# A change to a kernel

A Trainium2 kernel in Tile. Each change is traced through the code before it is run; then its result is given, and at the end why.

## The inputs

From the reference program:

~~~python
kernel_name = 'mk_adj_preln_d4_adj_256_4adb9f'
~~~

The reference program's inputs, by name, type and shape:

~~~text
x: float32 [128, 64, 256]
adj: float32 [64, 64]
L0_gnn_W1: float32 [512, 256]
L0_gnn_b1: float32 [512]
L0_gnn_g1: float32 [512]
L0_gnn_be1: float32 [512]
L0_gnn_W2: float32 [256, 512]
L0_gnn_b2: float32 [256]
L0_gnn_g2: float32 [256]
L0_gnn_be2: float32 [256]
L1_gnn_W1: float32 [256, 128]
L1_gnn_b1: float32 [128]
L1_gnn_W2: float32 [128, 256]
L1_gnn_b2: float32 [256]
L2_gnn_Wg0: float32 [256, 256]
L2_gnn_bg0: float32 [256]
L2_gnn_Wg1: float32 [256, 256]
L2_gnn_bg1: float32 [256]
L2_gnn_Wih: float32 [4, 1024, 256]
L2_gnn_Whh: float32 [4, 1024, 256]
L2_gnn_bih: float32 [4, 1024]
L2_gnn_bhh: float32 [4, 1024]
L3_gnn_W_lin: float32 [256, 256]
L3_gnn_W_val: float32 [256, 256]
L3_gnn_a: float32 [4, 64]
L3_gnn_W_out: float32 [256, 256]
L3_gnn_src: int32 [512]
L3_gnn_dst: int32 [512]
~~~

## The kernel

This version passes the check below. Parts that the changes do not touch are left out, as marked.

~~~python
from contextlib import ExitStack
import concourse.bass as bass
import concourse.tile as tile
from concourse import mybir
from concourse.masks import make_identity
from concourse._compat import with_exitstack
F32 = mybir.dt.float32
I32 = mybir.dt.int32
AF = mybir.ActivationFunctionType
ALU = mybir.AluOpType
AX = mybir.AxisListType
PSUM = bass.MemoryType.PSUM
# ... lines 13 to 18 left out
class Ops:
# ... lines 20 to 30 left out
    def ts(self, o, a, s1, op0, s2=None, op1=None):
        if op1 is None:
# ... lines 33 to 35 left out
    def stt(self, o, a, s, b, op0, op1, acc=None):
        if acc is None:
# ... lines 38 to 52 left out
class Eig:
    def __init__(self, tc, ctx, k):
        self.tc, self.nc, self.k = tc, tc.nc, k
        self.o = Ops(tc.nc)
        self.pool = ctx.enter_context(tc.tile_pool(name="eig", bufs=1))
        self.ps = ctx.enter_context(tc.tile_pool(name="eigps", bufs=2, space=PSUM))
        self.tiles = {}
# ... lines 60 to 65 left out
    def psum(self, n):
        return self.ps.tile([64, n], F32, name="eps")
# ... lines 68 to 75 left out
    def rsqrt(self, out, name, h):
        o = self.o
        t = self.root2(name, h)
        o.recip(out, t)
        o.ts(out, out, 2.0, ALU.mult)
# ... lines 81 to 99 left out
        self.P = t("P", 1)
# ... lines 101 to 127 left out
    def tridiagonal(self, S):
# ... lines 129 to 134 left out
        E = t("E", 64)
# ... lines 136 to 173 left out
        X = self.mm(ident[:, 62:63].to_broadcast([64, 64]), A)
        o.copy(E[:, 62:63], X[:, 63:64])
        dc = t("dc", 1)
        self.col_of(dc[:], A)
        D = t("D", 64)
        self.row_of(D[:], dc[:])
        return D, E, QT
    def split(self, D, E):
# ... lines 182 to 263 left out
        dc, ec = t("dc", 1), t("ec", 1)
        self.col_of(dc[:], d[:])
        self.col_of(ec[:], ez[:])
        DE = t("DE", 2, 16)
        for x, col in ((0, dc), (1, ec)):
# ... lines 269 to 280 left out
    def leaves_begin(self, DE, n):
# ... lines 282 to 306 left out
        H = t("H", 16, 8)
# ... lines 308 to 313 left out
    def sweep(self):
# ... lines 315 to 356 left out
        M, MR, NM = s16("M"), s16("MR"), s16("NM")
        o.ts(msk[:], J16, ln[:], ALU.is_ge, isq[:], ALU.mult)
        o.stt(M[:], J16, m[:], msk[:], ALU.is_lt, ALU.mult)
        o.ts(x[:], m[:], -1.0, ALU.add)
        o.stt(MR[:], J16, x[:], msk[:], ALU.is_lt, ALU.mult)
        o.ts(NM[:], M[:], -1.0, ALU.mult, 1.0, ALU.add)
# ... lines 363 to 403 left out
        o.cp(S[:, 0:15], M[:, 0:15], H[:, 0:15, 0])
        o.cp(C[:, 0:15], M[:, 0:15], H[:, 0:15, 1])
# ... lines 406 to 428 left out
        self.rsqrt(rn[:], "q_n", h[:])
# ... lines 430 to 450 left out
        o.cp(d[:, 1:16], M[:, 0:15], nd[:, 0:15])
# ... lines 452 to 497 left out
    def merge(self, QT, lam, w, rho, N):
# ... lines 499 to 501 left out
        same = self.SAME[:] if N == 32 else self.ones[:]
        s1 = lambda x: t("m_" + x, 1)
        s64 = lambda x: t("m_" + x, 64)
        DR, lt, eq, P = s64("DR"), s64("lt"), s64("eq"), s64("P")
# ... lines 506 to 514 left out
        X = t("X", N, 4)
# ... lines 516 to 540 left out
        CUR, NP, NN = t("CUR", 4), t("NP", 3), t("NN", 3)
# ... lines 542 to 546 left out
        for j in range(1, N):
            qc, dc, zc = (CUR[:, i:i + 1] for i in range(3))
# ... lines 549 to 551 left out
            o.sub(dt[:], dn, dc)
# ... lines 553 to 567 left out
            o.stt(NP[:, 1:2], dc, c2[:], a[:], ALU.mult, ALU.add)
            o.ts(a[:], dc, s2[:], ALU.mult)
# ... lines 570 to 582 left out
        D, Zr, F = R3[:, 0, :], R3[:, 1, :], R3[:, 2, :]
# ... lines 584 to 668 left out
        self.rsqrt(rr[:], "m_v", xx[:])
# ... lines 670 to 676 left out
    def vectors(self, S, U, UT):
        o, t = self.o, self.t
        D, E, QhT = self.tridiagonal(S)
# ... lines 680 to 686 left out
        o.copy(U, self.mm(GT[:], Z[:])[:])
        o.copy(UT, self.mm(Z[:], GT[:])[:])
GRID = 64
class Ordered:
    def __init__(self, owner, engine):
        self.owner, self.engine, self.last, self.hold = owner, engine, None, None
    def __getattr__(self, name):
        method = getattr(self.engine, name)
        def call(*a, **kw):
            i = method(*a, **kw)
            behind = self.last if self.owner.ordered else self.hold
            if behind is not None:
                self.owner.tc.add_manual_dep(i.ins, behind.ins.name, mybir.DependencyInfo(
                    mybir.DependencyClass.NoSync, mybir.DependencyReason.DATA), reason="issue order")
            if self.hold is None:
# ... lines 702 to 714 left out
        self.at = None
class Plan:
# ... lines 717 to 720 left out
    def place(self, x, at):
        x.at = at
        self.free[x.engine] = at + x.busy
        self.steps.append(x)
        if x.bank is not None:
            self.opened.append(x.bank)
    def start(self, x):
        needs, at = list(x.needs), self.free[x.engine]
        if x.bank is not None and len(self.opened) >= self.banks:
            needs += self.opened[-self.banks]
        for y in needs:
            if y.at is None:
# ... lines 733 to 735 left out
    def fill(self, engine, until):
        while True:
            best = None
            for x in self.queue[engine][:12]:
                at = self.start(x)
                if at is not None and at + x.busy <= until + self.slack[engine] and (best is None or at < best[0]):
                    best = at, x
            if best is None:
# ... lines 744 to 764 left out
class Fast:
    def __init__(self, tc, ctx, k):
        self.tc, self.nc, self.k = tc, k.nc, k
        self.o = Ops(k.nc)
        self.pool = ctx.enter_context(tc.tile_pool(name="fast", bufs=1))
        self.rows = ctx.enter_context(tc.tile_pool(name="fastr", bufs=3))
        self.ps = ctx.enter_context(tc.tile_pool(name="fastps", bufs=2, space=PSUM))
        self.psv = ctx.enter_context(tc.tile_pool(name="fastvps", bufs=1, space=PSUM))
        self.tiles = {}
# ... lines 774 to 777 left out
    def mm(self, *terms, p=64, n=64):
        ps = self.ps.tile([p, n], F32, name="fps")
        for i, (a, b) in enumerate(terms):
            self.nc.tensor.matmul(ps[:], a, b, start=i == 0, stop=i == len(terms) - 1)
        return ps
    def act(self, out, a, f, **kw):
        return self.nc.scalar.activation(out, a, f, **kw)
# ... lines 785 to 795 left out
        self.P = t("P", 64, 1)
# ... lines 797 to 820 left out
        X = self.X0 = t("X0", 128, 64)
# ... lines 822 to 826 left out
    def tridiagonal(self, S, made, plan):
# ... lines 828 to 840 left out
        def keep(name, a, b):
            now[name] = self.mm((a, b))
        d = go("T", lambda: keep("p", S, self.JR[:]), [made], 0.3, 0.5)
        d = go("V", lambda: o.copy(m[:], now["p"][:]), [d], 0.15, 0.28)
        d = go("T", lambda: keep("p", self.JR[:], m[:]), [d], 0.3, 0.5)
        rest = go("V", lambda: o.copy(A[:], now["p"][:]), [d], 0.15, 0.28)
        d = go("T", lambda: keep("p", bc(ident[:64, 63:64]), A[:]), [rest], 0.3, 0.5)
        def first():
            x = now["x"] = self.rows.tile([64, 65], F32, name="f_x", bufs=4)
# ... lines 850 to 857 left out
    def householder(self, c, now, go, row, h, rest, scalars, square):
# ... lines 859 to 866 left out
        def zy():
            now["zp"] = self.ps.tile([64, 64], F32, name="fps")
            nc.tensor.matmul(now["zp"][:, 0:c], bc(ident[0:c, c - 1:c], c), A[0:c, 0:c], start=True, stop=True)
            now["yp"] = self.ps.tile([64, 64], F32, name="fps")
# ... lines 871 to 874 left out
        def row_uk():
            nc.sync.dma_start(V[c:c + 1, 0:c], now["x"][0:1, 0:c])
            now["uk"] = self.rows.tile([64, 64], F32, name="f_uk")
            self.act(now["uk"][:, 0:c], x(0, c), AF.Copy, scale=KAP[:, c:c + 1])
# ... lines 879 to 884 left out
        def outer():
            uk, v = now["uk"], now["v"]
            p = now["p"] = self.ps.tile([64, 64], F32, name="fps")
            nc.tensor.matmul(p[0:c, 0:c], uk[0:1, 0:c], v[0:1, 0:c], start=True, stop=False)
            nc.tensor.matmul(p[0:c, 0:c], v[0:1, 0:c], uk[0:1, 0:c], start=False, stop=True)
        def row_x():
            now["x"] = self.rows.tile([64, 65], F32, name="f_x", bufs=4)
# ... lines 892 to 915 left out
    def reflectors(self):
# ... lines 917 to 919 left out
        p = self.ps.tile([64, 64], F32, name="fps")
# ... lines 921 to 924 left out
        N, NT, B = t("N0", 64, 64), t("NT0", 64, 64), t("B0", 64, 64)
        o.stt(N[:], self.mm((VT[:], VT[:]))[:], kc[:], self.low[:], ALU.mult, ALU.mult)
        p = self.ps.tile([64, 64], F32, name="fps")
        nc.tensor.transpose(p[:], N[:], ident)
        self.act(NT[:], p[:], AF.Copy)
        self.act(B[:], V[:], AF.Copy, scale=kc[:])
# ... lines 931 to 942 left out
    def scale(self):
# ... lines 944 to 952 left out
        D = t("D", 64, 64)
# ... lines 954 to 985 left out
    def poly(self, X, each):
        o, nc, t = self.o, self.nc, self.t
        PB = t("PB", 128, 33, 64)
        W = t("W", 128, 64)
# ... lines 990 to 1000 left out
    def values(self):
# ... lines 1002 to 1026 left out
        p = self.ps.tile([64, 65], F32, name="fps")
# ... lines 1028 to 1052 left out
    def twisted(self):
# ... lines 1054 to 1057 left out
        M, DR = t("M", 128, 64), t("DR", 128, 2, 64)
        o.ts(M[:], self.DD[:], nl[:], ALU.subtract)
        D, R = DR[:, 0, :], DR[:, 1, :]
        o.copy(D[:, 0:1], M[:, 0:1])
        nc.vector.memset(R[:, 63:64], 0.0)
        for s in range(63):
            o.recip(R[:, s:s + 1], D[:, s:s + 1])
            o.ts(D[:, s + 1:s + 2], R[:, s:s + 1], self.E2[:, s + 1:s + 2], ALU.mult, M[:, s + 1:s + 2], ALU.add)
# ... lines 1066 to 1069 left out
        o.sub(g[:], D[0:64, :], M[0:64, :])
# ... lines 1071 to 1133 left out
    def verdict(self, U):
# ... lines 1135 to 1168 left out
        p = self.mm((U, U))
        o.sub(row[:], p[:], self.k.ident[:64, :64])
        o.mul(row[:], row[:], row[:])
        o.red(x[:], row[:], ALU.max)
        o.ts(c[:], x[:], 2e-5 ** 2, ALU.is_le)
        good(c[:])
        bad, li = t("k_bad", 64, 1), t("k_badi", 64, 1, dt=I32)
        o.ts(bad[:], ok[:], 1.0, ALU.not_equal)
        p = self.mm((self.k.ones[:64, 0:64], bad[:]), n=1)
        o.copy(li[:], p[:])
        return li
    def vectors(self, U, UT):
        o, nc, t = self.o, self.nc, self.t
        self.scale()
        self.reflectors()
        self.values()
        self.twisted()
        ZT = t("ZT", 64, 64)
        p = self.ps.tile([64, 64], F32, name="fps")
        nc.tensor.transpose(p[:], self.zs[:], self.k.ident[:64, :64])
        self.act(ZT[:], p[:], AF.Copy)
        o.copy(U, self.mm((self.GT[:], ZT[:]))[:])
        self.act(UT, self.mm((ZT[:], self.GT[:]))[:], AF.Copy)
        return self.verdict(U)
B, N, D = 128, 64, 256
P = 128
NB = 16
TPB = 4
BT = 512
E = 512
HEADS = 4
NG = 4
LN_EPS = 1e-5
BN_EPS = 1e-5
class Ring:
    def __init__(self, places):
        self.places, self.k = places, 0
    def next(self):
        self.k += 1
        return self.places[(self.k - 1) % len(self.places)]
class Kernel:
    def __init__(self, tc, ctx, io):
        self.tc, self.nc, self.ctx, self.io = tc, Engines(tc), ctx, io
        self.o = Ops(self.nc)
        self.const = ctx.enter_context(tc.tile_pool(name="const", bufs=1))
        self.copies = 0
    def c(self, name, *shape, dt=F32):
        return self.const.tile(list(shape), dt, name=name)
    def mm(self, out, lhsT, rhs, start=True, stop=True):
        self.nc.tensor.matmul(out, lhsT, rhs, start=start, stop=stop)
    def act(self, out, a, f, **kw):
        self.nc.scalar.activation(out, a, f, **kw)
    def move(self, out, a):
        self.copies += 1
        if self.copies % 2:
            self.o.copy(out, a)
        else:
            self.act(out, a, AF.Copy)
    def rsqrt(self, pool, out, v, tag):
        o, sh = self.o, list(v.shape)
        y = pool.tile(sh, F32, name=tag + "_y")
        r = pool.tile(sh, F32, name=tag + "_r")
        self.act(y[:], v, AF.Sqrt)
        o.recip(r[:], y[:])
        o.mul(r[:], r[:], v)
        o.add(r[:], r[:], y[:])
        o.recip(r[:], r[:])
        o.ts(out, r[:], 2.0, ALU.mult)
    def begin(self):
        nc, o, io = self.nc, self.o, self.io
        self.ident = self.c("ident", P, P)
        make_identity(nc, self.ident)
        self.ones = self.c("ones", P, P)
        nc.vector.memset(self.ones[:], 1.0)
        self.A, self.AT = self.c("A", N, N), self.c("AT", N, N)
        nc.sync.dma_start(self.A[:], io["adj"])
        nc.sync.dma_start(self.AT[:], io["adj_t"])
        self.X = []
        for i in range(NB):
            self.X.append(self.c(f"X{i}", P, TPB, D))
            self.load_x(i)
# ... lines 1250 to 1264 stand in the diff
        I = self.ident[:N, :N]
        self.I2 = self.c("I2", N, P)
        o.copy(self.I2[:, 0:N], I)
# ... lines 1268 to 1274 stand in the diff
        V = lambda emit, *needs, busy=0.09, ready=0.22: plan.chain("V", emit, needs, busy, ready)
        now = {}
        def keep(name, a, b, p=64):
            now[name] = fast.mm((a, b), p=p)
        came = plan.chain("T", lambda: None, (), 0.0, 3.0)
        d = V(lambda: o.red(rs[:], self.A[:], ALU.add), came)
        d = V(lambda: o.red(cs[:], self.AT[:], ALU.add), came)
        g = V(lambda: o.stt(junk[:], self.A[:], 1.0, I, ALU.mult, ALU.mult, acc=dg[:]), came, busy=0.2, ready=0.3)
        d = V(lambda: o.add(cs[:], cs[:], rs[:]), d)
        d = deg0 = V(lambda: o.sub(deg[:, 0:1], cs[:], dg[:]), d, g)
        d = V(lambda: o.ts(deg[:, 1:2], deg[:, 0:1], 1.0, ALU.add), d)
        m = d = V(lambda: o.ts(dm[:], deg[:], 1e-30, ALU.max), d)
        q = plan.chain("S", lambda: self.act(y[:], dm[:], AF.Sqrt), [d], 0.13, 0.25)
        l = V(lambda: o.add(L[:], self.A[:], self.AT[:]), came)
        l = V(lambda: o.ts(L[:], L[:], -0.5, ALU.mult), l)
        l = V(lambda: o.stt(L[:], I, deg[:, 0:1], L[:], ALU.mult, ALU.add), l, deg0, ready=0.3)
        z = V(lambda: o.ts(pos[:], deg[:, 0:1], 0.0, ALU.is_gt), deg0)
        d = V(lambda: o.recip(r[:], y[:]), q)
        d = V(lambda: o.mul(r[:], r[:], dm[:]), d)
        d = V(lambda: o.add(r[:], r[:], y[:]), d)
        d = V(lambda: o.recip(r[:], r[:]), d)
        d = h = V(lambda: o.ts(di[:], r[:], 2.0, ALU.mult), d)
        d = z = V(lambda: o.mul(di[:, 0:1], di[:, 0:1], pos[:]), d, z)
        d = V(lambda: o.ts(dd[:, 0, :], I, di[:, 0:1], ALU.mult), d, busy=0.15, ready=0.28)
        d = plan.chain("T", lambda: keep("s", L[:], dd[:, 0, :]), [d, l], 0.3, 0.5)
        made = V(lambda: o.ts(self.S[:], now["s"][:], di[:, 0:1], ALU.mult), d, busy=0.15, ready=0.28)
        V = lambda emit, *needs: plan.beside("V", emit, needs, 0.15, 0.3)
        a = V(lambda: o.add(An[:], self.A[:], I), came)
        d = V(lambda: o.ts(dd[:, 1, :], I, di[:, 1:2], ALU.mult), h)
        def hat():
            now["h"] = fast.psv.tile([P, N], F32, name="fvps")
            self.mm(now["h"][:N, :], An[:], dd[:, 1, :])
        def both():
            now["b"] = fast.psv.tile([P, N], F32, name="fvps")
            self.mm(now["b"][:], self.I2[:], Ah[:])
        d = plan.beside("T", hat, [a, d], 0.3, 0.5)
        d = V(lambda: o.ts(Ah[:], now["h"][:N, :], di[:, 1:2], ALU.mult), d)
        d = plan.beside("T", both, [d], 0.3, 0.5)
        d = V(lambda: o.copy(self.BDH[0:64, 0:64], now["b"][0:64, :]), d)
        return made, V(lambda: o.copy(self.BDH[64:128, 64:128], now["b"][64:128, :]), d)
    def eigenvectors(self):
        nc = self.nc
        self.U, self.UT = self.c("U", N, N), self.c("UT", N, N)
        with ExitStack() as ex:
            fast = Fast(self.tc, ex, self)
            fast.constants()
            plan = Plan(dict(T=0.6, S=0.3, V=0.3), 5)
            made, mixes = self.adjacency(fast, plan)
            self.open0(ex)
            self.hidden0(plan, mixes)
            fast.tridiagonal(self.S[:], made, plan)
            nc.ordered = True
            plan.emit()
            nc.ordered = False
# ... lines 1329 to 1345 stand in the diff
        for name, bufs in pools:
# ... lines 1347 to 1369 stand in the diff
        n = len(blocks) * TPB
        st = pool.tile([P, n, 6], F32, name="m_st")
        d, v, y, r, m = (pool.tile([P, n], F32, name="m_" + x) for x in "dvyrm")
        m0, m1, q0, q1 = (st[:, :, x] for x in (1, 4, 2, 5))
        one = lambda k, i, j: ("V", lambda: nc.vector.bn_stats(st[:, TPB * k + j, :], self.X[i][:, j, :]))
        steps = [one(k, i, j) for k, i in enumerate(blocks) for j in range(TPB)]
        steps += [("V", lambda: o.sub(d[:], m0, m1)),
                  ("V", lambda: o.add(v[:], q0, q1)),
                  ("V", lambda: o.add(m[:], m0, m1)),
                  ("V", lambda: o.mul(d[:], d[:], d[:])),
                  ("V", lambda: o.stt(v[:], d[:], D / 4.0, v[:], ALU.mult, ALU.add)),
                  ("V", lambda: o.ts(v[:], v[:], 1.0 / D, ALU.mult, LN_EPS, ALU.add)),
                  ("S", lambda: self.act(y[:], v[:], AF.Sqrt)),
                  ("V", lambda: o.recip(r[:], y[:])),
                  ("V", lambda: o.mul(r[:], r[:], v[:])),
                  ("V", lambda: o.add(r[:], r[:], y[:])),
                  ("V", lambda: o.recip(r[:], r[:])),
                  ("V", lambda: o.ts(r[:], r[:], 2.0, ALU.mult)),
                  ("V", lambda: o.stt(m[:], m[:], -0.5, r[:], ALU.mult, ALU.mult))]
        r, m = (x[:].rearrange("p (i t) -> p i t", t=TPB) for x in (r, m))
        return r, m, steps
    def mix(self, psum, h, bd, out):
        for dc in range(2):
            p = psum.tile([P, BT], F32, name="ps")
            for j in range(TPB):
                self.mm(p[:, j * P:(j + 1) * P], h[:, j, dc * P:(dc + 1) * P], bd[:])
            out(dc, p)
    def weights(self, pool, name, ap):
        K, M = ap.shape
        t = pool.tile([P, K // P, M], F32, name=name)
        self.nc.sync.dma_start(t[:], ap.rearrange("(k p) m -> p k m", p=P))
        return t
    def columns(self, pool, name, ap):
        t = pool.tile([P, ap.shape[0] // P], F32, name=name)
        with self.nc.allow_non_contiguous_dma("a few values"):
            self.nc.sync.dma_start(t[:], ap.rearrange("(k p) -> p k", p=P))
        return t
    def everywhere(self, pool, name, ap):
        t = pool.tile([P, ap.shape[0]], F32, name=name)
        self.nc.sync.dma_start(t[:], ap.partition_broadcast(P))
        return t
    def affine(self, pool, tag, mean, var, b, g, be):
        o, n = self.o, b.shape[1]
        v, sc, sh, y, r = (pool.tile([P, n], F32, name=tag + x) for x in ("_v", "_sc", "_sh", "_y", "_r"))
        return sc, sh, [
            ("V", lambda: o.ts(v[:], var, BN_EPS, ALU.add)),
            ("S", lambda: self.act(y[:], v[:], AF.Sqrt)),
            ("V", lambda: o.recip(r[:], y[:])),
            ("V", lambda: o.mul(r[:], r[:], v[:])),
            ("V", lambda: o.add(r[:], r[:], y[:])),
            ("V", lambda: o.recip(r[:], r[:])),
            ("V", lambda: o.ts(sc[:], r[:], 2.0, ALU.mult)),
            ("V", lambda: o.mul(sc[:], sc[:], g[:])),
            ("V", lambda: o.add(v[:], mean, b[:])),
            ("V", lambda: o.sub(sh[:], b[:], v[:])),
            ("V", lambda: o.mul(sh[:], sh[:], sc[:])),
            ("V", lambda: o.add(sh[:], sh[:], be[:]))]
    def add_transposed(self, psum, i, source, name="pt"):
        for jj in range(0, TPB, 2):
            p = psum.tile([P, 2, D], F32, name=name)
            for j in range(2):
                for dc in range(2):
                    self.nc.tensor.transpose(p[:, j, dc * P:(dc + 1) * P], source(dc, jj + j), self.ident[:])
            x = self.X[i][:, jj:jj + 2, :]
            self.o.add(x, x, p[:])
    def part(self, i, dc):
        q = i % 4
        return self.big[i // 4][:, dc, q * BT:(q + 1) * BT]
    def nodes(self, q):
        return self.big[q][:].rearrange("p c (n b) -> p c n b", b=32)
    def open0(self, ctx):
        io = self.io
        cx, (self.w0, self.p0, self.ps0) = self.stage([("l0w", 1), ("l0", 2), ("l0ps", 5)])
        ctx.enter_context(cx)
        w = self.w0
        self.W0 = self.weights(w, "w0_1", io["L0_gnn_W1_t"]), self.weights(w, "w0_2", io["L0_gnn_W2_t"])
        self.v0 = [self.columns(w, "w0_" + n, io["L0_gnn_" + n]) for n in "b1 g1 be1 b2 g2 be2".split()]
        self.st1 = w.tile([P, 4, NB, 6], F32, name="st1")
        self.sums = w.tile([P, 2, 2, NB], F32, name="sums")
    def hidden(self, i, hc):
        return (self.X[i][:].rearrange("p (c t) d -> p c (t d)", c=2)[:, hc, :] if hc < 2
                else self.part(i, hc - 2))
    def hidden0(self, plan, mixes):
        nc, pool, psum, W1 = self.nc, self.p0, self.ps0, self.W0[0]
        beside, used, banks = plan.beside, {}, []
        for i in range(NB):
            if i % 4 == 0:
# ... lines 1457 to 1459 left out
                for n, (engine, emit) in enumerate(steps):
                    if n < 4 * TPB:
                        d.append(beside("V", emit, [came[n // TPB]] if came else [], 0.36, 0.45))
# ... lines 1463 to 1467 left out
    def hidden_block(self, i, r, m, plan, needs, used):
        nc, pool, psum, W1 = self.nc, self.p0, self.ps0, self.W0[0]
        beside, now = plan.beside, {}
        def relu(j):
            if j == 0:
                now["z"] = pool.tile([P, 4, BT], F32, name="z", bufs=3)
                now["h"] = now["z"][:, 0:2, :].rearrange("p c (t d) -> p (c t) d", d=D)
            self.act(now["h"][:, j, :], self.X[i][:, j, :], AF.Relu, scale=r[:, i % 4, j:j + 1],
                     bias=m[:, i % 4, j:j + 1])
        def mix(dc):
            p = now["m", dc] = psum.tile([P, BT], F32, name="ps")
            for j in range(TPB):
                self.mm(p[:, j * P:(j + 1) * P], now["h"][:, j, dc * P:(dc + 1) * P], self.BDH[:])
        def product(hc, kc):
            if kc == 0:
                now["p", hc] = psum.tile([P, BT], F32, name="ps")
            self.mm(now["p", hc][:], W1[:, kc, hc * P:(hc + 1) * P], now["z"][:, 2 + kc, :], kc == 0, kc == 1)
        h = [beside("S", lambda j=j: relu(j), needs, 0.52, 0.6) for j in range(TPB)]
        mixed = []
        for dc in range(2):
            bank = []
            x = beside("T", lambda dc=dc: mix(dc), h, 0.98, 1.1, bank)
            x = beside("S", lambda dc=dc: self.act(now["z"][:, 2 + dc, :], now["m", dc][:], AF.Copy), [x], 0.55, 0.65)
            bank.append(x)
            mixed.append(x)
        used[i], banks = [], []
        for hc in range(4):
            bank = []
            x = beside("T", lambda hc=hc: product(hc, 0), mixed, 0.86, 0.9, bank)
            x = beside("T", lambda hc=hc: product(hc, 1), [x], 0.86, 1.0)
            used[i].append(x)
            bank.append(beside("V", lambda hc=hc: nc.vector.bn_stats(self.st1[:, hc, i, :], now["p", hc][:]), [x],
                               0.62, 0.7))
            bank.append(beside("S", lambda hc=hc: self.act(self.hidden(i, hc), now["p", hc][:], AF.Copy),
                               [x] + h, 0.55, 0.65))
            banks += bank
        return banks
    def features0(self, plan, made, used):
        nc, o, pool, psum, W2 = self.nc, self.o, self.p0, self.ps0, self.W0[1]
        b1, g1, be1, b2, g2, be2 = self.v0
        beside, w = plan.beside, self.w0
        mv = w.tile([P, 4, 2], F32, name="bn1_mv")
        def sequence(steps, d):
            for engine, emit in steps:
                d = [beside(engine, emit, d, 0.12, 0.25)]
            return d
        flat = lambda x: x.rearrange("p s f -> p (s f)")
        d = [beside("V", lambda j=j: nc.vector.bn_aggr(mv[:, j, :], flat(self.st1[:, j, :, :])), made, 0.5, 0.65)
             for j in range(4)]
        sc1, sh1, steps = self.affine(w, "bn1", mv[:, :, 0], mv[:, :, 1], b1, g1, be1)
        ready = sequence(steps, d)
        st, m0 = w.tile([P, 2, 6], F32, name="bn2_st"), w.tile([P, 2, 2], F32, name="bn2_m")
        less = w.tile([P, 2], F32, name="bn2_less")
        s1, s2 = self.sums[:, 0], self.sums[:, 1]
        shifted, done = [], []
        for i in range(NB):
            now = {}
            def relu(hc, i=i, now=now):
                if hc == 0:
                    now["z"] = pool.tile([P, 4, BT], F32, name="z", bufs=3)
                self.act(now["z"][:, hc, :], self.hidden(i, hc), AF.Relu, scale=sc1[:, hc:hc + 1],
                         bias=sh1[:, hc:hc + 1])
                if hc == 3:
                    self.load_x(i)
            def product(oc, kc, i=i, now=now):
                if kc == 0:
                    now["p", oc] = psum.tile([P, BT], F32, name="ps")
                self.mm(now["p", oc][:], W2[:, kc, oc * P:(oc + 1) * P], now["z"][:, kc, :], kc == 0, kc == 3)
            def out(oc, i=i, now=now):
                self.act(self.part(i, oc), now["p", oc][:], AF.Copy, accum_out=s1[:, oc, i:i + 1])
            def square(oc, i=i, now=now):
                self.act(now["p", oc][:], now["p", oc][:], AF.Square, bias=less[:, oc:oc + 1],
                         accum_out=s2[:, oc, i:i + 1])
            z = [beside("S", lambda hc=hc, f=relu: f(hc), ready + used[13 + i],
                        0.7, 0.78) for hc in range(4)]
            used[16 + i] = []
            for oc in range(2):
                bank, x = [], None
                for kc in range(4):
                    x = beside("T", lambda oc=oc, kc=kc, f=product: f(oc, kc), [z[kc]] + ([x] if x else []), 0.86, 1.0,
                               None if kc else bank)
                used[16 + i].append(x)
                e = beside("S", lambda oc=oc, f=out: f(oc), [x] + z, 0.65, 0.8)
                bank.append(e)
                if i == 0:
                    x = beside("V", lambda oc=oc, now=now: nc.vector.bn_stats(st[:, oc, :], now["p", oc][:]), [x], 0.62, 0.7)
                    bank.append(x)
                    d = sequence([("V", lambda oc=oc: nc.vector.bn_aggr(m0[:, oc, :], st[:, oc, :])),
                                  ("V", lambda oc=oc: o.ts(less[:, oc:oc + 1], m0[:, oc, 0:1], -1.0, ALU.mult)),
                                  ("V", lambda oc=oc: o.ts(s2[:, oc, 0:1], m0[:, oc, 1:2], float(BT), ALU.mult))], [x])
                    shifted += d
                    done += d + [e]
                else:
                    x = beside("S", lambda oc=oc, f=square: f(oc), [e] + shifted, 0.65, 0.8)
                    bank.append(x)
                    done += [e, x]
        t = [w.tile([P, 2], F32, name="bn2_" + x) for x in "abc"]
        mean, var, q = (x[:] for x in t)
        sc2, sh2, steps = self.affine(self.const, "bn2", mean, var, b2, g2, be2)
        self.affine2 = sc2, sh2
        sequence([("V", lambda: o.red(mean, s1, ALU.add)),
                  ("V", lambda: o.red(var, s2, ALU.add)),
                  ("V", lambda: o.ts(mean, mean, 1.0 / (NB * BT), ALU.mult)),
                  ("V", lambda: o.add(q, mean, less[:])),
# ... lines 1572 to 1582 stand in the diff
        with cx:
            W1 = self.weights(w, "w1_1", io["L1_gnn_W1"])
# ... lines 1585 to 1593 stand in the diff
                if i + 1 < NB:
                    hs[i + 1] = self.norm(pool, i + 1)
                h = hs.pop(i)
                a = pool.tile([P, 2, BT], F32, name="a")
                self.mix(psum, h, self.BDU, lambda dc, p: self.move(a[:, dc, :], p[:]))
                p = psum.tile([P, BT], F32, name="ps")
                for kc in range(2):
                    self.mm(p[:], W1[:, kc, :], a[:, kc, :], kc == 0, kc == 1)
                z = pool.tile([P, BT], F32, name="z")
                self.act(z[:], p[:], AF.Relu, bias=b1[:, 0:1])
                for jj in range(0, TPB, 2):
                    p = ps2.tile([P, 2, D], F32, name="pt")
                    for j in range(2):
                        self.mm(p[:, j, :], z[:, (jj + j) * P:(jj + j + 1) * P], W2[:, 0, :])
                    y = pool.tile([P, 2, D], F32, name="y")
                    o.add(y[:], p[:], b2[:, None, :].to_broadcast([P, 2, D]))
                    p = ps2.tile([P, 2, D], F32, name="pt")
                    self.mm(p[:].rearrange("p a b -> p (a b)"), self.BDUT[:], y[:].rearrange("p a b -> p (a b)"))
                    x = self.X[i][:, jj:jj + 2, :]
                    o.add(x, x, p[:])
    def layer2(self):
        self.adjacency_layers()
        self.windows()
    def adjacency_layers(self):
        nc, o, io = self.nc, self.o, self.io
        cx, (w, pool, psum, ps2) = self.stage([("l2w", 1), ("l2", 2), ("l2ps", 4), ("l2bps", 2)])
        with cx:
            W0 = self.weights(w, "w2_0", io["L2_gnn_Wg0"])
            W1 = self.weights(w, "w2_1", io["L2_gnn_Wg1"])
            b0 = w.tile([1, D], F32, name="w2_b0")
            nc.sync.dma_start(b0[:], io["L2_gnn_bg0"][None, :])
            b1 = self.everywhere(w, "w2_b1", io["L2_gnn_bg1"])
            rs = w.tile([1, P], F32, name="w2_rs")
            p = psum.tile([P, BT], F32, name="ps")
            for j in range(2):
                self.mm(p[0:1, j * N:(j + 1) * N], self.ones[:N, 0:1], self.AT[:])
            o.copy(rs[:], p[0:1, 0:P])
            B0, N0 = w.tile([P, 2, P], F32, name="w2_B"), w.tile([P, 2, N], F32, name="w2_N")
            p = psum.tile([P, BT], F32, name="ps")
            for hc in range(2):
                self.mm(p[:, hc * P:(hc + 1) * P], b0[0:1, hc * P:(hc + 1) * P], rs[:])
            o.copy(B0[:], p[:, 0:2 * P].rearrange("p (h t) -> p h t", h=2))
            o.ts(N0[:], B0[:, :, 0:N], -1.0, ALU.mult)
            p = psum.tile([P, BT], F32, name="ps")
            for kc in range(2):
                self.mm(p[:, 0:D], B0[:, kc, :], W1[:, kc, :], kc == 0, kc == 1)
            o.add(b1[:], b1[:], p[:, 0:D])
            for i in range(NB):
                if i == 2:
                    with ExitStack() as ce:
                        epool = ce.enter_context(self.tc.tile_pool(name="l3e", bufs=1, side="right"))
                        epsum = ce.enter_context(self.tc.tile_pool(name="l3eps", bufs=1, space=PSUM))
                        nc.vector.hold, nc.scalar.hold, nc.tensor.hold = nc.vector.last, nc.scalar.last, nc.tensor.last
                        self.edges(self.w3, epool, epsum)
                        nc.vector.hold = nc.scalar.hold = nc.tensor.hold = None
                h = self.norm(pool, i)
                nc.sync.dma_start(self.spilled(i), self.X[i][:])
                a = pool.tile([P, 2, BT], F32, name="a")
                self.mix(psum, h, self.BDA, lambda dc, p: self.move(a[:, dc, :], p[:]))
                g = pool.tile([P, 2, BT], F32, name="g")
                for hc in range(2):
                    p = psum.tile([P, BT], F32, name="ps")
                    for kc in range(2):
                        self.mm(p[:], W0[:, kc, hc * P:(hc + 1) * P], a[:, kc, :], kc == 0, kc == 1)
                    o.tt(g[:, hc, :].rearrange("p (b n) -> p b n", n=N), p[:].rearrange("p (b n) -> p b n", n=N),
                         N0[:, hc, None, :].to_broadcast([P, BT // N, N]), ALU.max)
                y = pool.tile([P, TPB, D], F32, name="y")
                for jj in range(0, TPB, 2):
                    p = ps2.tile([P, 2, D], F32, name="pt")
                    for j in range(2):
                        for kc in range(2):
                            self.mm(p[:, j, :], g[:, kc, (jj + j) * P:(jj + j + 1) * P], W1[:, kc, :],
                                    kc == 0, kc == 1)
                    o.add(y[:, jj:jj + 2, :], p[:], b1[:, None, :].to_broadcast([P, 2, D]))
                v = self.nodes(i // 4)
                b = 8 * (i % 4)
                self.mix(psum, y, self.BDA, lambda dc, p: self.act(
                    v[:, dc, :, b:b + 8].rearrange("p n b -> p b n"), p[:].rearrange("p (b n) -> p b n", n=N), AF.Relu))
    def windows(self):
        nc, o, io = self.nc, self.o, self.io
        cx, (w, wq, gp, tp, zp, psum, pst) = self.stage([("lsw", 1), ("lswq", 1), ("lsg", 2), ("lst", 2), ("lsz", 2),
                                                         ("lsps", 7), ("lstps", 1)], "tile")
        with cx:
            bias = w.tile([P, 4, 8], F32, name="ls_b")
            bh = w.tile([P, 4, 8], F32, name="ls_bh")
            with nc.allow_non_contiguous_dma("a few values"):
                nc.sync.dma_start(bias[:], io["L2_gnn_bih"].rearrange("q (k p) -> p q k", p=P))
                nc.sync.dma_start(bh[:], io["L2_gnn_bhh"].rearrange("q (k p) -> p q k", p=P))
            o.add(bias[:], bias[:], bh[:])
# ... lines 1683 to 1685 left out
            self.lp = gp, tp, zp, psum, bias
            def load(ap, n, x):
                if x is None:
# ... lines 1689 to 1711 left out
            for p in range(1, 5):
# ... lines 1713 to 1716 left out
                for q in range(NG):
                    w0 = 0
                    for k in range(parts):
                        w1 = w0 + (nw - w0) // (parts - k)
                        chunks.append((q, w0, w1))
                        w0 = w1
                for n in range(0, len(chunks), 2):
                    if n == 2 and p < 4:
                        ready = weights(p + 1)
                    if n == 2 and p == 4:
                        self.fetch(0, 8)
                        for i in range(8):
                            self.back(i, pst, "pt")
                    two = [dict(q=q, w0=w0, w1=w1) for q, w0, w1 in chunks[n:n + 2]]
# ... lines 1731 to 1737 left out
    def back(self, i, psum, name):
        a = self.w3.tile([P, 2, BT], F32, name="ls_t", bufs=1)
        v, b = self.nodes(i // 4), 8 * (i % 4)
        for dc in range(2):
            self.move(a[:, dc, :].rearrange("p (b n) -> p b n", n=N),
                      v[:, dc, :, b:b + 8].rearrange("p n b -> p b n"))
        self.add_transposed(psum, i, lambda dc, j: a[:, dc, j * P:(j + 1) * P], name)
    def spilled(self, i):
        return self.xs[i * BT:(i + 1) * BT, :].rearrange("(t p) d -> p t d", p=P)
    def lstm(self, p, t, ch, Ws):
        o = self.o
        gp, tp, zp, psum, bias = self.lp
        w0, w1, H = ch["w0"], ch["w1"], self.nodes(ch["q"])
        nw = w1 - w0
        W = nw * 16
        at = slice(t + p * w0, t + p * (w1 - 1) + 1, p)
# ... lines 1754 to 1769 left out
        def gates(xs, fs):
            G = gp.tile([P, 2, 1024], F32, name="ls_g")
            if p == 1 and len(xs) == 1:
                for k in range(2):
                    ps = psum.tile([P, BT], F32, name="ps")
                    for kc in range(2):
                        self.mm(ps[:, 0:2 * W].rearrange("p (w b) -> p w b", b=32), Ws[0]["A"][k][kc][:, xs[0], :],
                                node(kc), kc == 0, kc == 1)
                    self.act(G[:, 0, 2 * W * k:2 * W * (k + 1)].rearrange("p (h w b) -> p h w b", h=2, b=16),
                             ps[:, 0:2 * W].rearrange("p (w h b) -> p h w b", h=2, b=16), fs[0],
                             bias=bias[:, p - 1, 2 * xs[0] + k:2 * xs[0] + k + 1])
# ... lines 1781 to 1784 left out
            def product(m, bank, first):
                if first:
                    banks[bank] = psum.tile([P, 2, 256], F32, name="ps")
# ... lines 1788 to 1795 left out
            def b(x, k):
                return bias[:, p - 1, 2 * x + k:2 * x + k + 1]
            Z = zp.tile([P, 2, 256], F32, name="ls_z")[:, 0:n, 0:W]
            U = self.u_.next().rearrange("p (x w) -> p x w", x=2)[:, 0:n, 0:W]
# ... lines 1800 to 1802 left out
            o.add(U, Z, product(7, "f", True))
            o.add(V[:, :, 1, 1], U, product(5, "d", True))
            a = product(2, "a", False)
            for i, x in enumerate(xs):
                self.act(V[:, i, 0, 0], a[:, i], fs[i], bias=b(x, 0))
            o.add(V[:, :, 1, 0], Z, product(4, "f", False))
            for i, x in enumerate(xs):
                self.act(V[:, i, 1], V[:, i, 1], fs[i], bias=b(x, 1))
            o.add(V[:, :, 0, 1], Z, product(3, "d", False))
            for i, x in enumerate(xs):
                self.act(V[:, i, 0, 1], V[:, i, 0, 1], fs[i], bias=b(x, 0))
# ... lines 1814 to 1833 left out
    def edges(self, w, pool, psum):
# ... lines 1835 to 1859 left out
        ps = [psum.tile([P, E], F32, name=f"ps{x}") for x in range(2)]
        for c in range(4):
            o.ts(cmp[:], row[:], key[:, c:c + 1], ALU.is_lt)
            o.red(rank[:, c:c + 1], cmp[:], ALU.add)
            perm = pool.tile([P, E], F32, name="ed_perm", bufs=2)
            o.ts(perm[:], J[:], rank[:, c:c + 1], ALU.is_equal)
            for x in range(2):
                self.mm(ps[x][:], col[:, x, c:c + 1].to_broadcast([P, P]), perm[:], c == 0, c == 3)
        srt = []
        for x in range(2):
            s = pool.tile([P, E], F32, name=f"ed_s{x}")
            o.copy(s[:], ps[x][:])
# ... lines 1872 to 1878 left out
        for a, y in ((self.OS, self.OST), (self.OD, self.ODT)):
            p = psum.tile([P, 4, N], F32, name="ps0")
# ... lines 1881 to 1892 left out
        p = psum.tile([P, E], F32, name="ps0")
# ... lines 1894 to 1897 left out
        self.act(self.logA[:], p[0:1, :], AF.Ln, bias=eps[:])
# ... lines 1899 to 1905 left out
    def layer3(self):
        nc, o, io = self.nc, self.o, self.io
        cx, (w,) = self.stage([("l3x", 1)], "tile")
        with cx:
            cy, pools = self.stage([("l3", 2), ("l3v", 2), ("l3s", 1), ("l3r", 6), ("l3ps", 5), ("l3cps", 1), ("l3yps", 1)], "tile")
            with cy:
# ... lines 1912 to 1924 left out
                for g in range(8 * NG + LAG + 2):
# ... lines 1926 to 1943 left out
                    if g < 8:
                        self.back(8 + g, pools[4], "ps")
# ... lines 1946 to 1951 left out
    def turned(self, st, i, pool, vp, sp, rp, psum, psc, psy):
        h = self.norm(pool, i)
        hT = st["hT"] = pool.tile([P, 2, BT], F32, name="hT", bufs=1)
        for dc in range(2):
            p = psum.tile([P, BT], F32, name="ps")
            for j in range(TPB):
                self.nc.tensor.transpose(p[:, j * P:(j + 1) * P], h[:, j, dc * P:(dc + 1) * P], self.ident[:])
            self.move(hT[:, dc, :], p[:])
    def queries(self, st, i, WQV, pool, vp, sp, rp, psum, psc, psy):
        o, hT = self.o, st["hT"]
        Q = rp.tile([P, TPB, D], F32, name="Q", bufs=2)
        V = st["V", i] = rp.tile([P, TPB, D], F32, name="XV", bufs=7)
        st["Q", i] = Q
        for j in range(TPB):
            p = psum.tile([P, BT], F32, name="ps")
# ... lines 1967 to 1973 left out
        lin, pr = st["lin", i // 4], sp.tile([P, TPB, D], F32, name="lin_p")
        o.mul(pr[:], Q[:], self.a02[:, None, :].to_broadcast([P, TPB, D]))
# ... lines 1976 to 1980 left out
    def score(self, st, g, pool, vp, sp, rp, psum, psc, psy):
        rs = st["r"] = []
        Q = st["Q", g // 2]
        for fc in range(2):
            for k in range(4):
                s = slice(64 * (k % 2), 64 * (k % 2) + 64)
                p = psum.tile([P, E], F32, name="ps")
                self.mm(p[:], Q[s, 2 * (g % 2) + k // 2, fc * P:(fc + 1) * P], self.S2[s, :])
                r = rp.tile([P, E], F32, name="r", bufs=8)
                self.act(r[:], p[:], AF.Relu)
# ... lines 1991 to 2001 left out
    def softmax(self, st, q, pool, vp, sp, rp, psum, psc, psy):
# ... lines 2003 to 2005 left out
        e, m, m2 = (vp.tile([P, E], F32, name="sm_" + x, bufs=1) for x in ("e", "m", "m2"))
# ... lines 2007 to 2019 left out
    def edgewise(self, st, q, pool, vp, sp, rp, psum, psc, psy):
        nc, o, e = self.nc, self.o, st["e", q]
        at = st["at", q] = vp.tile([P, 4, 2, 8, 2, HEADS], F32, name="at")
        p = psum.tile([P, 4, P], F32, name="ps")
# ... lines 2024 to 2029 left out
    def between(self, st, g, pool, vp, sp, rp, psum, psc, psy):
        o, at, i = self.o, st["at", g // 8], g % 8
        A = psum.tile([P, 2, HEADS, N], F32, name="ps")
        for c in range(0, 4, 2):
            W = []
            for x in range(2):
                w = vp.tile([P, 2, 8, N], F32, name="aw", bufs=5)
# ... lines 2037 to 2045 left out
    def weighted(self, st, g, pool, vp, sp, rp, psum, psc, psy):
# ... lines 2047 to 2054 left out
        y = st["y", g] = vp.tile([P, 2, 2, 2, N], F32, name="y", bufs=3)
# ... lines 2056 to 2058 left out
    def output(self, st, g, WO, pool, vp, sp, rp, psum, psc, psy):
        y = st["y", g]
        p = psum.tile([P, 2, D], F32, name="ps")
# ... lines 2062 to 2068 left out
    def run(self):
        self.begin()
        dram = self.ctx.enter_context(self.tc.tile_pool(name="xs", bufs=1, space=bass.MemoryType.DRAM))
        self.xs = dram.tile([B * N, D], F32, name="xs")
        cx, pools = self.stage([(f"big{q}", 1) for q in range(NG)])
        with cx:
# ... lines 2075 to 2077 left out
            self.w3 = self.ctx.enter_context(self.tc.tile_pool(name="l3w", bufs=1, side="right"))
# ... lines 2079 to 2081 left out
def kernel_body(ctx: ExitStack, tc: tile.TileContext, io: dict):
# ... lines 2083 to 2111 left out
~~~

## The check

Each version is built for the chip and then run in the instruction-level simulator with its race detector on. The run must end, and the outputs must be finite and agree with the reference within bounds. A version can fail by a data race, a semaphore race, a deadlock, NaN or inf, wrong values, a read of memory that it has not written, or a refusal by the build. The simulator fills memory that was never written with NaN and refuses most reads of bytes that still belong to an earlier tile. Tile gives a tile its slot at its first write; tiles of one tag take their slots in the order in which the code first writes them, while other ready work may be reordered; a deadlock over slots is found when the kernel is built.

## Change 1, to the kernel above

~~~diff
--- before.py
+++ after.py
@@ -1250,15 +1250,11 @@
     def load_x(self, i):
         x = self.io["x"].rearrange("b n d -> (b n) d")
         self.nc.sync.dma_start(self.X[i][:], x[i * BT:(i + 1) * BT, :].rearrange("(t p) d -> p t d", p=P))
-    def block_diagonal(self, name, M, psum):
-        nc = self.nc
-        bd = self.c(name, P, P)
-        nc.vector.memset(bd[:], 0.0)
-        p = psum.tile([P, N], F32, name="adj_ps")
+    def block_diagonal(self, bd, M, psum):
+        p = psum.tile([P, N], F32, name="ps")
         self.mm(p[:], self.I2[:], M)
         self.o.copy(bd[0:64, 0:64], p[0:64, :])
         self.o.copy(bd[64:128, 64:128], p[64:128, :])
-        return bd
     def adjacency(self, fast, plan):
         nc, o = self.nc, self.o
         t = lambda n, *s: fast.t("a_" + n, N, *s)
@@ -1268,7 +1264,10 @@
         o.copy(self.I2[:, N:P], I)
         self.S = self.c("S", N, N)
         self.BDH = self.c("BDH", P, P)
+        self.BDA, self.BDU, self.BDUT = (self.c(n, P, P) for n in ("BDA", "BDU", "BDUT"))
         nc.vector.memset(self.BDH[:], 0.0)
+        for bd in (self.BDA, self.BDU, self.BDUT):
+            nc.gpsimd.memset(bd[:], 0.0)
         rs, cs, dg, deg, junk = t("rs", 1), t("cs", 1), t("dg", 1), t("deg", 2), t("junk", N)
         di, dm, pos, y, r = t("di", 2), t("dm", 2), t("pos", 1), t("y", 2), t("r", 2)
         dd, An, Ah, L = t("dd", 2, N), t("An", N), t("Ah", N), t("L", N)
@@ -1329,17 +1328,21 @@
             left = fast.vectors(self.U[:], self.UT[:])
             plan.rest()
             plan.emit()
+            for bd, M in ((self.BDU, self.U), (self.BDUT, self.UT), (self.BDA, self.AT)):
+                self.block_diagonal(bd, M[:], self.ps0)
+            for i in range(2):
+                self.end0(i, self.ps0, "ps")
+            self.norm0 = self.factors(self.w0, 0, self.const)
             bad = nc.values_load(left[0:1, 0:1], min_val=0, max_val=64)
         with self.tc.If(bad > 0):
             with ExitStack() as ex:
                 eig = Eig(self.tc, ex, self)
                 eig.constants()
                 eig.vectors(self.S[:], self.U[:], self.UT[:])
-        with ExitStack() as cx:
-            psum = cx.enter_context(self.tc.tile_pool(name="adjps", bufs=2, space=PSUM))
-            self.BDA = self.block_diagonal("BDA", self.AT[:], psum)
-            self.BDU = self.block_diagonal("BDU", self.U[:], psum)
-            self.BDUT = self.block_diagonal("BDUT", self.UT[:], psum)
+            with ExitStack() as cx:
+                psum = cx.enter_context(self.tc.tile_pool(name="adjps", bufs=2, space=PSUM))
+                self.block_diagonal(self.BDU, self.U[:], psum)
+                self.block_diagonal(self.BDUT, self.UT[:], psum)
     def stage(self, pools, waits="pool"):
         cx = ExitStack()
         got = []
@@ -1347,23 +1350,27 @@
             kw = dict(space=PSUM) if name.endswith("ps") else {}
             got.append(cx.enter_context(self.tc.tile_pool(name=name, bufs=bufs, reuse_waits=waits, **kw)))
         return cx, got
-    def norm(self, pool, i, h=None):
+    def factors(self, pool, i, keep=None):
         nc, o = self.nc, self.o
         X = self.X[i]
-        if h is None:
-            h = pool.tile([P, TPB, D], F32, name="h")
         st = pool.tile([P, TPB, 6], F32, name="n_st")
         mv = pool.tile([P, TPB, 2], F32, name="n_mv")
-        v, r, m = (pool.tile([P, TPB], F32, name="n_" + x) for x in "vrm")
+        v = pool.tile([P, TPB], F32, name="n_v")
+        r, m = ((keep or pool).tile([P, TPB], F32, name="n_" + x) for x in "rm")
         for j in range(TPB):
             nc.vector.bn_stats(st[:, j, :], X[:, j, :])
         for j in range(TPB):
             nc.vector.bn_aggr(mv[:, j, :], st[:, j, :])
         o.ts(v[:], mv[:, :, 1], LN_EPS, ALU.add)
-        self.rsqrt(pool, r[:], v[:], "n")
+        self.rsqrt(pool, r[:], v[:], "nq")
         o.stt(m[:], mv[:, :, 0], -1.0, r[:], ALU.mult, ALU.mult)
+        return r, m
+    def norm(self, pool, i, h=None, by=None):
+        if h is None:
+            h = pool.tile([P, TPB, D], F32, name="h")
+        r, m = by or self.factors(pool, i)
         for j in range(TPB):
-            self.act(h[:, j, :], X[:, j, :], AF.Relu, scale=r[:, j:j + 1], bias=m[:, j:j + 1])
+            self.act(h[:, j, :], self.X[i][:, j, :], AF.Relu, scale=r[:, j:j + 1], bias=m[:, j:j + 1])
         return h
     def norms(self, pool, blocks):
         nc, o = self.nc, self.o
@@ -1572,11 +1579,11 @@
                   ("V", lambda: o.mul(q, q, q)),
                   ("V", lambda: o.stt(var, var, 1.0 / (NB * BT), q, ALU.mult, ALU.subtract)),
                   ("V", lambda: o.ts(var, var, 0.0, ALU.max))] + steps, done)
-    def end0(self, i, psum):
+    def end0(self, i, psum, name="pt"):
         sc2, sh2 = self.affine2
         for oc in range(2):
             self.act(self.part(i, oc), self.part(i, oc), AF.Identity, scale=sc2[:, oc:oc + 1], bias=sh2[:, oc:oc + 1])
-        self.add_transposed(psum, i, lambda dc, j: self.part(i, dc)[:, j * P:(j + 1) * P])
+        self.add_transposed(psum, i, lambda dc, j: self.part(i, dc)[:, j * P:(j + 1) * P], name)
     def layer1(self):
         o, io = self.o, self.io
         cx, (w, pool, psum, ps2, ps0) = self.stage([("l1w", 1), ("l1", 2), ("l1ps", 3), ("l1bps", 3), ("l1eps", 2)])
@@ -1585,9 +1592,7 @@
             W2 = self.weights(w, "w1_2", io["L1_gnn_W2"])
             b1 = self.columns(w, "w1_b1", io["L1_gnn_b1"])
             b2 = self.everywhere(w, "w1_b2", io["L1_gnn_b2"])
-            self.end0(0, ps0)
-            self.end0(1, ps0)
-            hs = {0: self.norm(pool, 0)}
+            hs = {0: self.norm(pool, 0, by=self.norm0)}
             for i in range(NB):
                 if i + 2 < NB:
                     self.end0(i + 2, ps0)
~~~

### Trace

1. The diff, hunk by hunk.
- `block_diagonal`: takes `bd` as an argument, drops the allocation and `nc.vector.memset`, and renames the PSUM tag from "adj_ps" to "ps".
- `adjacency`: allocates `BDA`, `BDU`, `BDUT` ([128,128] fp32, pool const) and zeroes them with `nc.gpsimd.memset`.
- `eigenvectors`: three `block_diagonal` calls on `self.ps0`, `end0(0)`, `end0(1)` with tag "ps", and `factors(self.w0, 0, self.const)` move before `values_load`. Inside the `If`, `BDU` and `BDUT` are rebuilt with pool `adjps`.
- `norm` splits into `factors` and `norm`. `n_r`, `n_m` go to `keep` when it is given. The rsqrt prefix changes from "n" to "nq".
- `end0`: new `name` argument, passed to `add_transposed`.
- `layer1`: the two `end0` calls go, and `norm(pool, 0, by=self.norm0)` is used.

2. Zeroing on GpSimd. The targets are SBUF tiles of pool const, so the ban on GpSimd touching PSUM does not apply; the Trainium skill, page "GPSIMD Engine Reference", lists memset among its operations. The three memsets write three different tiles, so no Q7 core reads what another wrote. The memset writes all 128×128 elements, and the later Vector copies overwrite `[0:64,0:64]` and `[64:128,64:128]` of the same tile, a write after write that Tile tracks. The off-diagonal blocks hold zero before `mix` reads `bd[:]`.

3. Does `nc.gpsimd` exist on `nc`? `self.nc` is `Engines(tc)`, whose class body is in lines 702 to 714, left out. The printed lines do not decide this, so no verdict rests on it.

4. `block_diagonal` on `ps0`. Pool `l0ps` has 5 slots of tag "ps", previously all [128,512] fp32, one 2 KiB bank each. The new tile is [128,64] fp32, 256 bytes, under the same tag, so the slot size stays one bank. `self.mm(p[:], self.I2[:], M)` has lhsT [64,128] and rhs [64,64], giving [128,64] with start and stop true. `I2` is written in `adjacency` by two copies, columns 0:64 and 64:128. `U` and `UT` are written at the end of `fast.vectors`, and `AT` by the DMA in `begin`. Each `p` has one matmul and two Vector readers, then is released.

5. PSUM total before the `If`: `fastps` 2, `fastvps` 1, `l0ps` 5, which is 8 banks. A second tag "pt" in `l0ps` would need 5 more. Does one appear? `self.end0(i, self.ps0, "ps")` passes the name through to `psum.tile([P, 2, D], F32, name=name)`, and 2·256·4 = 2048 bytes fits the slot exactly. The count stays at 8.

6. Slots of "ps" in write order: after the plan's last tiles come BDU, BDUT, BDA, then `end0(0)` jj=0, jj=2, then `end0(1)` jj=0, jj=2. That is seven tiles over five slots. The sixth needs a released slot. The BDU tile is released by two copies that depend only on its matmul and on the memset, neither of which needs a later slot. No cycle forms.

7. Inputs of `end0` at its new place. `self.affine2` is set in `features0`, whose tiles `sc2`, `sh2` are in const. `self.part(i, oc)` is written by `out`, and `X[i]` is reloaded by `load_x(i)` at `hc == 3`. All are plan steps. The call of `features0` and the body of `plan.rest` are not printed. `features0` uses `self.p0` and `self.ps0`, which close with `ex`, so its steps are emitted inside this block, and the printed `plan.rest()`, `plan.emit()` are the last plan calls in it. The new lines follow them, so the writers are traced first.

8. `end0` by hand. For i=0, `part(0, oc)` is `big[0][:, oc, 0:512]`; for i=1 it is columns 512:1024. The affine map runs in place once each. At jj=0 four transposes fill `p[:, j, dc*128:(dc+1)*128]`, the full 512 columns, and Vector adds to `X[i][:, 0:2, :]`; jj=2 covers rows 2:4. In `layer1` the loop runs `end0(i + 2)` for i=0..13, blocks 2..15. Each block gets `end0` exactly once, with none doubled and none lost. `self.big` belongs to pools opened in `run` around the layers.

9. Does `end0` depend on the eigenvectors? It reads `part`, `sc2`, `sh2`, `ident` and `X` only. Running it before the `If` leaves the values unchanged whichever branch is taken.

10. `factors(self.w0, 0, self.const)`. It reads `X[0]` after `end0(0)` added to it, the same data the old `norm(pool, 0)` saw. New tags in `l0w` (bufs 1): `n_st` 96 bytes, `n_mv` 32, `n_v`, `nq_y`, `nq_r` 16 each, each allocated once. `n_r` and `n_m` go to const, bufs 1, once, and survive both the close of `ex` and the `If`. The SBUF growth is small, and the three 512-byte BD tiles were in const already, though now live earlier. The total cannot be formed from the printed lines.

11. The prefix "nq". With prefix "n", the rsqrt scratch `n_r` shared a tag with the output `r`, both live at `o.ts(out, r[:], 2.0, ALU.mult)`. In a pool of one slot that would deadlock. Here the output lies in const and the scratch is `nq_r`, so the two never share a slot. In the later pools `l1`, `l2`, `l3` (bufs 2) the change adds one small tag and lowers the pressure on `n_r`.

12. `by or self.factors(pool, i)`: `by` is a non-empty tuple for block 0, so it is taken; with `None`, `factors` runs. `(keep or pool)` selects const when given. Between `factors` and `layer1`, `X[0]` has no printed writer, so the Relu with `r[:, j:j+1]`, `m[:, j:j+1]` for j=0..3 pairs statistics with matching data. The add into `X[0]` at trip i=0 comes after `hs[0]` is formed.

13. Inside the `If`. The `ex` stack with 8 banks is closed before it. `eigps` (2 banks) closes before `adjps` (2 banks) opens. The rebuild reads `U`, `UT` after `eig.vectors` rewrote them and overwrites the same diagonal blocks; the zeros from step 2 remain. When the branch is skipped, `BDU` and `BDUT` hold the fast result written in step 4. `BDA` depends on `AT` alone and needs no rebuild. No tile is first written only in the branch and read outside it.

14. Could a rejected fast `U` leak? It is now copied into `BDU` before the verdict is loaded. With `bad > 0` both diagonal blocks are fully overwritten, and no other element came from `U`. The matmul with `I2` already read finite or non-finite `U` only as `verdict` did in `self.mm((U, U))`, so no new exposure of `U` arises.

15. Engine neighbours. New Vector copies read PSUM with a single input; `copy(bd[64:128, 64:128], p[64:128, :])` keeps its partitions. `o.add(x, x, p[:])` has one PSUM input. Each PSUM tile owns a bank, and Tile serialises same-bank pairs across engines. The removed `adjps` block after the `If` carried its own tile dependencies, which reappear on the new tiles.

16. Weighing. No fault follows from the printed lines. The riskiest new access is `end0` on the full PSUM in `l0ps`, closed by the argument `"ps"` in `self.end0(i, self.ps0, "ps")`, and next the lifetime of the block-0 factors, closed by `self.const` as `keep`. Residual risk lies in unseen lines: the `Engines` wrapper and SBUF space. The forecast is a pass.

Verdict before the run: it passes the check (chance of passing: 80 in 100).

### Result

The version passed the check. It also gave the right result on a Trainium2 chip.

## Why change 1 passed

A near version deadlocked:

~~~text
DeadlockException: Deadlock detected!
Tile n_r_3942 (needed by I-3960, InstTensorScalarPtr from kernel.py::696) is waiting for a slot of tag 'n_r' (without tag= or offset=, a tile's tag is its name) of pool 'const' (bufs=1); all of that tag's slots are held by n_r_3954.
Tile n_r_11143 (needed by I-11161, InstTensorScalarPtr from kernel.py::696) is waiting for a slot of tag 'n_r' (without tag= or offset=, a tile's tag is its name) of pool 'l1' (bufs=2); all of that tag's slots are held by n_r_11067, n_r_11155.
[cut]
~~~

From that version to this one:

~~~diff
--- before.py
+++ after.py
@@ -1333,5 +1333,5 @@
             for i in range(2):
                 self.end0(i, self.ps0, "ps")
-            self.norm0 = self.factors(self.const, 0)
+            self.norm0 = self.factors(self.w0, 0, self.const)
             bad = nc.values_load(left[0:1, 0:1], min_val=0, max_val=64)
         with self.tc.If(bad > 0):
@@ -1351,10 +1351,11 @@
             got.append(cx.enter_context(self.tc.tile_pool(name=name, bufs=bufs, reuse_waits=waits, **kw)))
         return cx, got
-    def factors(self, pool, i):
+    def factors(self, pool, i, keep=None):
         nc, o = self.nc, self.o
         X = self.X[i]
         st = pool.tile([P, TPB, 6], F32, name="n_st")
         mv = pool.tile([P, TPB, 2], F32, name="n_mv")
-        v, r, m = (pool.tile([P, TPB], F32, name="n_" + x) for x in "vrm")
+        v = pool.tile([P, TPB], F32, name="n_v")
+        r, m = ((keep or pool).tile([P, TPB], F32, name="n_" + x) for x in "rm")
         for j in range(TPB):
             nc.vector.bn_stats(st[:, j, :], X[:, j, :])
@@ -1362,5 +1363,5 @@
             nc.vector.bn_aggr(mv[:, j, :], st[:, j, :])
         o.ts(v[:], mv[:, :, 1], LN_EPS, ALU.add)
-        self.rsqrt(pool, r[:], v[:], "n")
+        self.rsqrt(pool, r[:], v[:], "nq")
         o.stt(m[:], mv[:, :, 0], -1.0, r[:], ALU.mult, ALU.mult)
         return r, m
~~~

The weakest place was the block-0 factors, which must outlive the pools of `ex` and so lie in `const`, a pool with `bufs=1`. In `rsqrt` the scratch is named `tag + "_r"`, and the last line, `o.ts(out, r[:], 2.0, ALU.mult)`, reads that scratch while first writing the output.

The deciding rule comes from the message: a tile's tag is its name, and a tile waits for a free slot of its tag in its pool. The near version called `self.factors(self.const, 0)` with prefix "n", so output and scratch were both `n_r` in `const`. The message has `n_r_3942`, needed by I-3960, waiting on the one slot held by `n_r_3954`. These are the output, first written by the tensor-scalar instruction that ends `rsqrt`, and the scratch; the scratch cannot be released before the instruction that waits. The wait listed in `l1` is likely a consequence. No program was built.

The earlier passing kernel had the same shared name, but called `norm` only with pools of `bufs=2`, which held both tiles.

Here `self.factors(self.w0, 0, self.const)` leaves the scratch in `l0w` and puts only `n_r` and `n_m` in `const`, and `self.rsqrt(pool, r[:], v[:], "nq")` renames it `nq_r`. Either edit alone would likely part the pair (not run).

The trace in hindsight. The forecast was right. Step 11 decided it, by finding that scratch and output shared the tag `n_r` and that one slot would deadlock. Step 16 ranked the PSUM tag above this risk.

Step 10 holds on the BD tiles, in size and in timing, and the sums of steps 4 to 6 and 10 stand on recount.

Steps 3 and 7 rested on left-out lines (`Engines`, the call of `features0`). The build and run settle those doubts and the SBUF space. Whether the `If` branch of steps 13 and 14 was taken is not shown.

To carry over. When a helper is moved to a pool with fewer slots, list every tile name it and its callees build, prefixes included. Check that tiles of one name live in the same instruction do not outnumber that tag's slots in the pool.
